# Forward substitution over all four batches at once, with wider PSUM and SBUF use, a shared exponential buffer, one-load reciprocals and an identity built on chip

A Trainium2 kernel in raw Bass, reviewed for correctness before it was run.

## The reference

~~~python
import numpy as np
import jax
import jax.numpy as jnp
def _softmax(x, axis=-1):
    return jax.nn.softmax(x, axis=axis)
def _gelu(x):
    return jax.nn.gelu(x, approximate=True)
def _silu(x):
    return jax.nn.silu(x)
def _sigmoid(x):
    return jax.nn.sigmoid(x)
def _layernorm(x, axis=-1, eps=1e-05):
    m = jnp.mean(x, axis=axis, keepdims=True)
    v = jnp.var(x, axis=axis, keepdims=True)
    return (x - m) / jnp.sqrt(v + eps)
def _scatter_add(tgt, idx, src, axis=0):
    return tgt.at[idx].add(src)
def _segment_sum(src, seg, n):
    return jax.ops.segment_sum(src, seg, n)
kernel_name = 'mk_adaln_d1_jaxref_r8_700f6c'
def setup_inputs(seed: int=0):
    np.random.seed(seed)
    _w = jnp.asarray
    def _L0_attn_setup():
        import jax, jax.numpy as jnp
        import numpy as np
        HID = 128
        NH = 16
        HD = HID // NH
        RD = int(HD * 0.25)
        B = 2
        S = 256
        ROPE_BASE = 10000.0
        def _rotary_tables(seq_len):
            inv_freq = 1.0 / ROPE_BASE ** (jnp.arange(0, RD, 2, dtype=jnp.float32) / RD)
            t = jnp.arange(seq_len, dtype=jnp.float32)
            freqs = jnp.outer(t, inv_freq)
            emb = jnp.concatenate([freqs, freqs], axis=-1)
            return (jnp.cos(emb)[None, None], jnp.sin(emb)[None, None])
        def _rotate_half(x):
            x1, x2 = jnp.split(x, 2, axis=-1)
            return jnp.concatenate([-x2, x1], axis=-1)
        key = jax.random.key(seed)
        ks = jax.random.split(key, 4)
        hidden_states = jax.random.normal(ks[0], (B, S, HID), jnp.float32)
        Wqkv = jax.random.normal(ks[1], (3 * HID, HID), jnp.float32) * HID ** (-0.5)
        bqkv = jnp.zeros((3 * HID,), jnp.float32)
        Wd = jax.random.normal(ks[2], (HID, HID), jnp.float32) * HID ** (-0.5)
        bd = jnp.zeros((HID,), jnp.float32)
        return {'hidden_states': hidden_states, 'Wqkv': Wqkv, 'bqkv': bqkv, 'Wd': Wd, 'bd': bd}
    _L0_attn_in = _L0_attn_setup()
    def _L0_ffn_setup():
        import jax, jax.numpy as jnp
        import numpy as np
        HID = 128
        INTER = 512
        RDIM = 128
        HEADS = 4
        NUM_EXPERTS = 2048
        NUM_KEYS = 128
        TOPK = 8
        B, T = (2, 256)
        key = jax.random.key(seed)
        ks = jax.random.split(key, 8)
        s = lambda fan_in: 1.0 / np.sqrt(fan_in)
        return {'hidden_states': jax.random.normal(ks[0], (B, T, HID), jnp.float32), 'Wq': jax.random.normal(ks[1], (HEADS * RDIM, HID), jnp.float32) * s(HID), 'keys': jax.random.normal(ks[2], (HEADS, NUM_KEYS, 2, RDIM // 2), jnp.float32) * s(RDIM // 2), 'down_embed': jax.random.normal(ks[3], (NUM_EXPERTS, HID), jnp.float32) * 0.02, 'up_embed': jax.random.normal(ks[4], (NUM_EXPERTS, HID), jnp.float32) * 0.02, 'Wg': jax.random.normal(ks[5], (INTER, HID), jnp.float32) * s(HID), 'Wu': jax.random.normal(ks[6], (INTER, HID), jnp.float32) * s(HID), 'Wd': jax.random.normal(ks[7], (HID, INTER), jnp.float32) * s(INTER)}
    _L0_ffn_in = _L0_ffn_setup()
    _L0_c = _w((lambda *s: np.random.randn(*s).astype(np.float32) * 0.05)(4, 128))
    _L0_wmod = _w((lambda *s: np.random.randn(*s).astype(np.float32) * 0.05)(128, 6 * 128) * 128 ** (-0.5))
    _d = {'L0_attn_hidden_states': _L0_attn_in['hidden_states'], 'L0_attn_Wqkv': _L0_attn_in['Wqkv'], 'L0_attn_bqkv': _L0_attn_in['bqkv'], 'L0_attn_Wd': _L0_attn_in['Wd'], 'L0_attn_bd': _L0_attn_in['bd'], 'L0_ffn_Wq': _L0_ffn_in['Wq'], 'L0_ffn_keys': _L0_ffn_in['keys'], 'L0_ffn_down_embed': _L0_ffn_in['down_embed'], 'L0_ffn_up_embed': _L0_ffn_in['up_embed'], 'L0_ffn_Wg': _L0_ffn_in['Wg'], 'L0_ffn_Wu': _L0_ffn_in['Wu'], 'L0_ffn_Wd': _L0_ffn_in['Wd'], 'L0_c': _L0_c, 'L0_wmod': _L0_wmod}
    _x0 = _d['L0_attn_hidden_states']
    _d['L0_attn_hidden_states'] = jax.random.normal(jax.random.fold_in(jax.random.key(seed), 1), (4, 1024, 128), dtype=_x0.dtype)
    del _x0
    return _d
def reference(L0_attn_hidden_states, L0_attn_Wqkv, L0_attn_bqkv, L0_attn_Wd, L0_attn_bd, L0_ffn_Wq, L0_ffn_keys, L0_ffn_down_embed, L0_ffn_up_embed, L0_ffn_Wg, L0_ffn_Wu, L0_ffn_Wd, L0_c, L0_wmod):
    def _L0_attn_ref(hidden_states, Wqkv, bqkv, Wd, bd):
        import jax, jax.numpy as jnp
        import numpy as np
        HID = 128
        NH = 16
        HD = HID // NH
        RD = int(HD * 0.25)
        B = 2
        S = 256
        ROPE_BASE = 10000.0
        def _rotary_tables(seq_len):
            inv_freq = 1.0 / ROPE_BASE ** (jnp.arange(0, RD, 2, dtype=jnp.float32) / RD)
            t = jnp.arange(seq_len, dtype=jnp.float32)
            freqs = jnp.outer(t, inv_freq)
            emb = jnp.concatenate([freqs, freqs], axis=-1)
            return (jnp.cos(emb)[None, None], jnp.sin(emb)[None, None])
        def _rotate_half(x):
            x1, x2 = jnp.split(x, 2, axis=-1)
            return jnp.concatenate([-x2, x1], axis=-1)
        b, s, _ = hidden_states.shape
        qkv = hidden_states @ Wqkv.T + bqkv
        qkv = qkv.reshape(b, s, 3, NH, HD).transpose(2, 0, 3, 1, 4)
        q, k, v = (qkv[0], qkv[1], qkv[2])
        cos, sin = _rotary_tables(s)
        q_rot, q_pass = (q[..., :RD], q[..., RD:])
        k_rot, k_pass = (k[..., :RD], k[..., RD:])
        q_rot = q_rot * cos + _rotate_half(q_rot) * sin
        k_rot = k_rot * cos + _rotate_half(k_rot) * sin
        q = jnp.concatenate([q_rot, q_pass], axis=-1)
        k = jnp.concatenate([k_rot, k_pass], axis=-1)
        scale = HD ** (-0.5)
        logits = jnp.einsum('bhqd,bhkd->bhqk', q, k) * scale
        causal_mask = jnp.triu(jnp.full((s, s), -jnp.inf, dtype=logits.dtype), 1)
        probs = jax.nn.softmax(logits + causal_mask, axis=-1)
        L = jnp.eye(s, dtype=probs.dtype) - jnp.tril(probs, -1)
        rhs = jnp.diagonal(probs, axis1=-2, axis2=-1)[..., None] * v
        A = jax.scipy.linalg.solve_triangular(L, rhs, lower=True)
        attn_output = A.transpose(0, 2, 1, 3).reshape(b, s, HID)
        return attn_output @ Wd.T + bd
    def _L0_ffn_ref(hidden_states, Wq, keys, down_embed, up_embed, Wg, Wu, Wd):
        import jax, jax.numpy as jnp
        import numpy as np
        HID = 128
        INTER = 512
        RDIM = 128
        HEADS = 4
        NUM_EXPERTS = 2048
        NUM_KEYS = 128
        TOPK = 8
        B, T = (2, 256)
        b, t, _ = hidden_states.shape
        q = hidden_states @ Wq.T
        q = q.reshape(b, t, 2, HEADS, RDIM // 2)
        q = jnp.transpose(q, (2, 0, 1, 3, 4))
        sim = jnp.einsum('pbthn,hkpn->pbthk', q, keys)
        sx, ix = jax.lax.top_k(sim[0], TOPK)
        sy, iy = jax.lax.top_k(sim[1], TOPK)
        all_scores = (sx[..., :, None] + sy[..., None, :]).reshape(b, t, HEADS, TOPK * TOPK)
        all_indices = (ix[..., :, None] * NUM_KEYS + iy[..., None, :]).reshape(b, t, HEADS, TOPK * TOPK)
        scores, pk = jax.lax.top_k(all_scores, TOPK)
        indices = jnp.take_along_axis(all_indices, pk, axis=-1)
        down = down_embed[indices]
        up = up_embed[indices]
        w = jnp.einsum('btd,bthkd->bthk', hidden_states, down)
        w = jax.nn.silu(w) * jax.nn.softmax(scores, axis=-1)
        experts_states = jnp.einsum('bthk,bthkd->btd', w, up)
        mlp = jax.nn.silu(hidden_states @ Wg.T) * (hidden_states @ Wu.T) @ Wd.T
        return mlp + experts_states
    x = L0_attn_hidden_states
    mod = (_silu(L0_c) @ L0_wmod).reshape(L0_c.shape[0], 6, 1, -1)
    sa, ca, ga, sb, cb, gb = (mod[:, 0], mod[:, 1], mod[:, 2], mod[:, 3], mod[:, 4], mod[:, 5])
    ga = (2 * (ga >= 0) - 1) * jnp.maximum(jnp.abs(ga), 0.25)
    gb = (2 * (gb >= 0) - 1) * jnp.maximum(jnp.abs(gb), 0.25)
    h = _layernorm(x, axis=-1) * (1 + ca) + sa
    x = x + ga * _L0_attn_ref(h, L0_attn_Wqkv, L0_attn_bqkv, L0_attn_Wd, L0_attn_bd)
    h = _layernorm(x, axis=-1) * (1 + cb) + sb
    x = x + gb * _L0_ffn_ref(h, L0_ffn_Wq, L0_ffn_keys, L0_ffn_down_embed, L0_ffn_up_embed, L0_ffn_Wg, L0_ffn_Wu, L0_ffn_Wd)
    return x
_drawn_inputs = setup_inputs
def setup_inputs(seed=0):
    import zlib
    import numpy as np
    out = dict(_drawn_inputs(seed))
    spreads = {'L0_attn_bqkv': (0.0, 0.1), 'L0_attn_bd': (0.0, 0.355)}
    factors = {'L0_ffn_Wq': 8.0, 'L0_ffn_keys': 8.0, 'L0_ffn_down_embed': 8.0, 'L0_ffn_up_embed': 8.0}
    for name, (base, spread) in spreads.items():
        noise = np.random.default_rng([zlib.crc32(name.encode()), seed]).standard_normal(out[name].shape)
        drawn = base * np.exp(spread * noise) if base else spread * noise
        out[name] = jnp.asarray(drawn.astype(out[name].dtype))
    for name, factor in factors.items():
        out[name] = (out[name] * factor).astype(out[name].dtype)
    return out
~~~

## The kernel before

This version passed the check below.

Parts that the change does not touch are left out, as marked.

~~~python
import concourse.bass as bass
from concourse import mybir
from contextlib import ExitStack
F32 = mybir.dt.float32
BF16 = mybir.dt.bfloat16
U32 = mybir.dt.uint32
ALU = mybir.AluOpType
ACT = mybir.ActivationFunctionType
AX = mybir.AxisListType
B, S, D = 4, 1024, 128
P = 128
NI = S // P
H, HD = 16, 8
G2 = H // 2
SCALE = HD ** -0.5
EPS = 1e-5
INTER, RH, NKEY, NEXP, TOPK = 512, 4, 128, 2048, 8
HALF = 64
NB = 32
NC = P // NB
KR = 48
SLOTS = RH * TOPK + 1
PIECE = SLOTS // 3
BIG = -1.0e30
C_ID, C_MASK, C_BONES = 0, P, 2 * P
C_COS = C_BONES + H
C_SIN = C_COS + S
C_EYE = C_SIN + S
C_DZ = C_EYE + NB * NB
C_IOTA = C_DZ + HD + 1
C_ALL = C_IOTA + TOPK
def constants():
    import numpy as np
    c = np.zeros((P, C_ALL), np.float32)
    c[:, C_ID:C_ID + P] = np.eye(P)
    c[:, C_MASK:C_MASK + P] = np.triu(np.full((P, P), BIG), 1)
    row = np.arange(P)
    hh, d, g2 = row // 64, row // 8 % 8, row % 8
    c[row, C_BONES + 2 * g2 + hh] = 1.0
    t = np.arange(S, dtype=np.float32)
    cos, sin = np.cos(t), np.sin(t)
    c[:, C_COS:C_COS + S] = np.where(d[:, None] < 2, cos[None], 1.0)
    c[:, C_SIN:C_SIN + S] = np.where(d[:, None] == 0, -sin[None], np.where(d[:, None] == 1, sin[None], 0.0))
    c[:, C_EYE:C_EYE + NB * NB] = np.eye(NB).reshape(1, -1)
    c[:, C_DZ + HD] = 1.0
    c[:, C_IOTA:C_IOTA + TOPK] = np.arange(TOPK)
    return c
def adaln_block(nc, x, wqkv, bqkv, wd, bd, wq, keys, down, up, wg, wu, wd2, cc, wmod, cst_in, out):
    ctx = ExitStack()
    with ctx:
        def sb(name, shape, dt=F32, at=ctx):
            return at.enter_context(nc.sbuf_tensor(name, shape, dt))
        def sem(name):
            return ctx.enter_context(nc.semaphore(name))
        def dram(name, shape, dt):
            return nc.dram_tensor(name, shape, dt, kind="Internal").ap()
        qs_d = dram("qs_d", [B, 2, KR, G2, S], BF16)
        ks_d = dram("ks_d", [B, 2, KR, G2, S], BF16)
        ed_d = dram("ed_d", [B, P, G2, 2, P], F32)
        rd_d = dram("rd_d", [B * H, P], F32)
        z_d = dram("z_d", [P, 2, NB, NB], F32)
        table = dram("table", [NEXP, 2 * D], F32)
        cst = sb("cst", [P, C_ALL])
        xs = sb("xs", [P, B, NI, D])
        mod = sb("mod", [P, B, 6, D])
        wT = sb("wT", [P, 24, D])
        bdrow = sb("bdrow", [1, D])
        ones1 = sb("ones1", [1, P])
        a_all = sb("a_all", [P, B, NI, H, HD + 1])
        ident = cst[:, C_ID:C_ID + P]
        pb = [ctx.enter_context(nc.psum_tensor(f"pb{i}", [P, 1024], F32)) for i in range(4)]
        names = ("w_in", "tab_in", "c_ready", "wt_ps", "wt_sb", "silu_c", "scb", "mod_ps", "mod_sb", "setup_dve", "pool_c",
# ... lines 73 to 75 left out
                 "m_ld", "kd_ld", "ke_ld", "ke2_ld", "q_ld", "rT_sb", "rn_ps", "max_lg", "max_red", "mx_ready", "mT_done", "qm_ready", "e_lg", "exp_done",
                 "av_done", "ed_masked", "ast_ready", "ast2_ready", "r_done", "r_evac", "ed_st", "a_ready",
                 "rd_ready", "rdT_ps", "rdT_sb", "rd_st", "x_ld", "r_ld", "es_ready", "z_ready", "z_st",
                 "vt_ld", "rr_ready", "px_done", "acur", "acc_done",
# ... lines 80 to 117 left out
        t1 = sb("t1", [P, S], at=prep)
        t2 = sb("t2", [P, S], at=prep)
        qf = sb("qf", [P, S], at=prep)
        kf = sb("kf", [P, S], at=prep)
        prod = sb("prod", [P, S], at=prep)
        qkp = sb("qkp", [P, 2, 3, S], BF16, at=prep)
        prep.close()
        qm = sb("qm", [P, G2, P], BF16, at=att)
        mraw = sb("mraw", [P, H, 2], at=att)
        mfin = sb("mfin", [P, H], at=att)
        esub = sb("esub", [P, B, H], at=att)
        es = sb("es", [P, B, H], at=att)
        et = sb("et", [P, 2, 8, P], at=att)
        ed = sb("ed", [P, G2, 2, P], at=att)
        ast = sb("ast", [P, NI - 1, H, HD + 1], at=att)
        rsb = sb("rsb", [P, B, H, HD + 1], at=att)
        rdn = sb("rdn", [P, B, H], at=att)
        rn = sb("rn", [P, B, H, HD], at=att)
        rdT = sb("rdT", [B * H, P], at=att)
        xb = sb("xb", [P, 2, NB, NB], at=att)
        rdb = sb("rdb", [P, 2, NB], at=att)
        zb = sb("zb", [P, 2, NB, NB], at=att)
        tb = sb("tb", [P, 2, NB, NB], at=att)
        edb = sb("edb", [P, 2, H, P], at=att)
        vtb = sb("vtb", [P, 2, H, NB], at=att)
        rts = sb("rts", [P, 4, P], at=att)
        rr = sb("rr", [P, 2, H, HD], at=att)
        acur = sb("acur", [P, 2, H, HD], at=att)
        att.close()
        ffn = ctx
        gbuf = sb("gbuf", [P, 2, SLOTS, 2 * D], at=ffn)
        pr = sb("pr", [P, PIECE, D], at=ffn)
        pu = sb("pu", [P, 2, PIECE, D], at=ffn)
        h2 = sb("h2", [P, 2, B, D], at=ffn)
        h2T = sb("h2T", [P, B, P], at=ffn)
        st2 = sb("st2", [P, B, 6], at=ffn)
        mv2 = sb("mv2", [P, B, 2], at=ffn)
        sd2 = sb("sd2t", [P, B], at=ffn)
        rs2 = sb("rs2", [P, B], at=ffn)
        sg = sb("sgt", [P, 2, 512], at=ffn)
        qT = sb("qT", [P, 4, B, P], at=ffn)
        sv = sb("sv", [P, 2, B, RH, TOPK], at=ffn)
        iv = sb("iv", [P, 2, B, RH, TOPK], U32, at=ffn)
        ivf = sb("ivf", [P, 2, B * RH, TOPK], at=ffn)
        scs = sb("scs", [P, B * RH, TOPK], at=ffn)
        pos = sb("pos", [P, B * RH, TOPK], U32, at=ffn)
        pab = sb("pab", [P, 2, B * RH * TOPK], U32, at=ffn)
        pabf = sb("pabf", [P, 2, B * RH * TOPK], at=ffn)
        isel = sb("isel", [P, 2, B * RH * TOPK], at=ffn)
        ef = sb("ef", [P, B * RH * TOPK], at=ffn)
        ei = sb("ei", [P, 2, B * RH * TOPK], U32, at=ffn)
        wsub = sb("wsub", [P, B * RH, TOPK], at=ffn)
        wex = sb("wex", [P, B * RH, TOPK], at=ffn)
        wsum = sb("wsum", [P, B * RH], at=ffn)
        wrs = sb("wrs", [P, B * RH], at=ffn)
        coef = sb("coef", [P, 2, B, SLOTS], at=ffn)
        wd_s = sb("wd_s", [P, SLOTS], at=ffn)
        ws = sb("ws", [P, SLOTS], at=ffn)
        wc = sb("wc", [P, 2, SLOTS], at=ffn)
        ot = sb("ot", [P, 2, D], at=ffn)
        tf = sg[:, 0, :].rearrange("p (b d) -> p b d", b=B)
        ac = sg[:, 1, :].rearrange("p (b d) -> p b d", b=B)
        aT = qT[:, 0, :, :]
        hid = cst[:, C_COS:C_COS + INTER * B].rearrange("p (c b n) -> p c b n", c=4, b=B)
        allsc = cst[:, C_EYE:C_EYE + B * RH * TOPK * TOPK].rearrange("p (m a c) -> p m a c", a=TOPK, c=TOPK)
        oh = cst[:, C_EYE:C_EYE + B * RH * TOPK * TOPK].rearrange("p (m a) -> p m a", a=TOPK)
        print("sbuf left", nc.sbuf_bytes_remaining)
        def chunks_before(i):
            return 4 * sum(2 * (j + 1) for j in range(i))
        def chunk(i, b, n):
            return chunks_before(i) + b * (2 * (i + 1)) + n
        def mcount(i):
            return H * (1 if i < 4 else 2)
        def mlg(i, b, n):
            return 4 * sum(mcount(j) for j in range(i)) + b * mcount(i) + n
        def off(i, b, n):
            return 4 * sum(2 * j for j in range(i)) + b * (2 * i) + n
        def blocks(i, n):
            res = []
            for k in range(4):
                for hh in range(2):
                    g2, j = (4 * n + k, i) if n < 2 else (4 * (n % 2) + k, (n - 2) // 2)
                    res.append((hh * 4 + k, g2, hh, j))
            return res
        rT = pb[3][:, 0:512].rearrange("p (g n) -> p g n", g=4)
        rback = pb[3][:, 512:1024].rearrange("p (g q d) -> p g q d", g=4, q=4)
        px = [t.rearrange("p (h d) -> p h d", h=H) for t in (pb[3][:, 512:640], pb[1][:, 0:128])]
        pacc = [t.rearrange("p (h d) -> p h d", h=H) for t in (pb[1][:, 512:640], pb[2][:, 0:128])]
        gathered, out_st = ("gathered_even", "gathered_odd"), ("out_even", "out_odd")
        def run_units(eng, unit):
            with eng.Fori(0, NI // 2 - 1) as two:
                unit(2 * two, 0, True)
                unit(2 * two + 1, 1, True)
            unit(NI - 2, 0, True)
            unit(NI - 1, 1, False)
        block = ctx.enter_context(nc.Block())
        NSETUP_IN = [0]
        @block.sync
        def _(sp):
            w = s["w_in"]
            def ld(dst, src):
                sp.dma_start(dst, src).then_inc(w, 16)
                NSETUP_IN[0] += 1
            ld(cst[:, :], cst_in)
            ld(wnat[:, 0:3, :], wqkv.rearrange("(t p) d -> p t d", p=P))
            ld(wnat[:, 3, :], wd)
# ... lines 224 to 270 left out
            for n, (i, b) in enumerate(steps):
# ... lines 272 to 279 left out
                sp.wait_ge(s["ed_masked"], n + 1)
                sp.dma_start(ed_d[b], ed[:, :, :, :]).then_inc(s["ed_st"], 16)
                sp.wait_ge(s["ed_st"], 16 * (n + 2))
                for c in range(NC):
                    sp.dma_start(xb[b * 32 + c * 8:b * 32 + c * 8 + 8, :, :, :],
                                 ed_d[b, c * NB:(c + 1) * NB, :, :, c * NB:(c + 1) * NB].rearrange("j g e i -> g e j i")
                                 ).then_inc(s["x_ld"], 16)
                if after:
                    if ia:
                        sp.wait_ge(s["e_lg"], chunk(i, b, 2 + 2 * min(ha, i) - 1) + 1)
                        load_ke(*after, 0)
                    if n + 2 < len(steps):
                        sp.wait_ge(s["mx_ready"], n + 2)
                        load_km(*steps[n + 2])
                    if ia > ha:
                        sp.wait_ge(s["e_lg"], chunk(i, b, 2 * (i + 1) - 1) + 1)
                        load_ke(*after, 1)
                if b == B - 1:
                    sp.wait_ge(s["rdT_sb"], i + 1)
                    sp.dma_start(rd_d, rdT[:, :]).then_inc(s["rd_st"], 16)
                    sp.wait_ge(s["rd_st"], 16 * (i + 1))
                    rv = rd_d.rearrange("(b g e) (c n) -> b c g e n", b=B, e=2, c=NC)
                    for bb in range(B):
                        for c in range(NC):
                            sp.dma_start(rdb[bb * 32 + c * 8:bb * 32 + c * 8 + 8, :, :], rv[bb, c]).then_inc(s["r_ld"], 16)
                    sp.wait_ge(s["z_ready"], i + 1)
                    sp.dma_start(z_d, zb[:, :, :, :]).then_inc(s["z_st"], 16)
                    sp.wait_ge(s["z_st"], 16 * (i + 1))
                    zv = z_d.rearrange("(b c g) e k i -> b c k (g e) i", b=B, c=NC)
                    for pair in range(B // 2):
                        sp.wait_ge(s["a_ready"], 4 * i + 2 * pair + 1)
                        for m in range(2):
                            sp.dma_start(edb[:, m, :, :], ed_d[2 * pair + m].rearrange("j g e i -> j (g e) i")).then_inc(s["vt_ld"], 16)
                            for c in range(NC):
                                sp.dma_start(vtb[c * NB:(c + 1) * NB, m, :, :], zv[2 * pair + m, c]).then_inc(s["vt_ld"], 16)
            sp.wait_ge(s["tab_in"], 32)
            sp.wait_ge(s["pool_c"], 2)
            for w in range(2):
                sp.dma_start(gbuf[:, w, SLOTS - 1, :], table[NEXP - 1:NEXP, :].broadcast_to([P, 2 * D])).then_inc(s["tab_in"], 16)
            sp.sem_inc(s["out_even"], 16)
            sp.sem_inc(s["out_odd"], 16)
            with sp.Fori(0, NI) as i:
                for t in range(B):
                    sp.wait_ge(s["out_ready"], 4 * i + t + 1)
                    sp.dma_start(out[t, bass.ds(i * P, P), :], ot[:, t % 2, :]).then_inc(s[out_st[t % 2]], 16)
            for w in range(2):
                sp.wait_ge(s[out_st[w]], 16 * (B * NI // 2 + 1))
        @block.gpsimd
        def _(g):
# ... lines 329 to 333 left out
            nc.gpsimd.memset(mx[:, :, :], 0.0).then_inc(s["c_ready"], 1)
            nc.gpsimd.memset(a_all[:, :, :, :, :], 1.0).then_inc(s["c_ready"], 1)
            g.wait_ge(s["c_ready"], 7)
            g.sem_inc(s["pool_c"], 1)
            zero = g.to_reg(0.0)
            last_gathered = g.to_reg(NEXP - 2)
            for i in range(NI):
                half = (i + 1) // 2
                with g.Fori(0, B) as b:
                    step = 4 * i + b
                    if i:
                        g.wait_ge(s["a_ready"], 4 * i + 1)
                        g.wait_ge(s["av_done"], off(i, b, 0) - 2 * (i - half) + 2)
                        nc.gpsimd.tensor_copy(ast[:, 0:half, :, :], a_all[:, b, 0:half, :, :]).then_inc(s["ast_ready"], 1)
                        if i > half:
                            wait_alone(g, "r_done", step, "passed_pool")
                            nc.gpsimd.tensor_copy(ast[:, half:i, :, :], a_all[:, b, half:i, :, :]).then_inc(s["ast2_ready"], 1)
                    wait_alone(g, "exp_done", chunk(i, b, 1) + 1 + 2, "passed_pool")
                    nc.gpsimd.affine_select(out=ed[:, :, :, :], in_=ed[:, :, :, :], compare_op=ALU.is_ge, fill=zero, base=0,
                                            pattern=[[0, 2], [0, G2], [1, P]], channel_multiplier=-1).then_inc(s["ed_masked"], 1)
            g.wait_ge(s["a_ready"], 4 * NI + 1)
            nc.gpsimd.memset(gbuf[:, :, :, :], 0.0).then_inc(s["pool_c"], 1)
            g.wait_ge(s["tab_in"], 64)
# ... lines 357 to 367 left out
        def _(a):
            a.wait_ge(s["w_in"], 16 * NSETUP_IN[0])
            nc.scalar.activation(sc[:, :], cT[:, :], ACT.Silu).then_inc(s["silu_c"], 1)
            for n in range(6):
                a.wait_ge(s["wt_ps"], n + 1)
                nc.scalar.activation(wT[:, 4 * n:4 * n + 4, :], pb[n % 4][:, 0:512].rearrange("p (t d) -> p t d", d=D), ACT.Copy).then_inc(s["wt_sb"], 1)
            with a.Fori(0, B) as b:
                a.wait_ge(s["var_ready"], b + 1)
                nc.scalar.activation(sd[:, :], rs[:, :], ACT.Sqrt).then_inc(s["sd_ready"], 1)
                a.wait_ge(s["hT_ps"], b + 1)
                nc.scalar.activation(hT[:, :], pb[0][:, :], ACT.Copy).then_inc(s["hT_sb"], 1)
                a.wait_ge(s["v_ps"], b + 1)
                nc.scalar.activation(v_all[:, b, :, :, :].rearrange("p i h d -> p (i h d)"), pb[0][:, :], ACT.Copy).then_inc(s["v_sb"], 1)
                a.wait_ge(s["ld_ps"], b + 1)
                nc.scalar.activation(ldg[:, b, :, :].rearrange("p i h -> p (i h)"), pb[3][:, 0:NI * H], ACT.Copy).then_inc(s["ld_sb"], 1)
            a.sem_inc(s["exp_done"], 2)
            def exps(i, b):
                step = 4 * i + b
                for n in range(2 * (i + 1)):
                    a.wait_ge(s["e_lg"], chunk(i, b, n) + 1)
                    src = pb[1 + n % 2][:, :].rearrange("p (e k i) -> p e k i", e=2, k=4)
                    if n < 2:
                        if n == 0:
                            a.wait_ge(s["ed_st"], 16 * (step + 1))
                        dst = ed[:, 4 * n:4 * n + 4, :, :].rearrange("p k e i -> p e k i")
                    else:
                        a.wait_ge(s["av_done"], off(i, b, n - 2) + 1)
                        dst = et[:, n % 2, :, :].rearrange("p (e k) i -> p e k i", e=2)
                    nc.scalar.activation(dst, src, ACT.Exp, scale=SCALE).then_inc(s["exp_done"], 1)
                a.wait_ge(s["r_done"], step + 1)
                nc.scalar.activation(rts[:, :, :].rearrange("p g n -> p (g n)"), pb[3][:, 0:512], ACT.Copy).then_inc(s["rT_sb"], 1)
            for i in range(NI):
                with a.Fori(0, B - 1) as b:
                    exps(i, b)
                a.wait_ge(s["mx_ready"], 4 * (i + 1))
                nc.scalar.activation(es[:, :, :], esub[:, :, :], ACT.Exp, scale=SCALE).then_inc(s["es_ready"], 1)
                exps(i, B - 1)
                with a.Fori(0, B // 2) as pair:
                    for c in range(NC):
                        rows = slice(c * NB, (c + 1) * NB)
                        for m in range(2):
                            n = 8 * (2 * i + pair) + 2 * c + m
                            a.wait_ge(s["px_done"], n + 1)
                            if c == 0:
                                a.wait_ge(s["a_ready"], 4 * i + 2 * pair + 1)
                            nc.scalar.activation(acur[rows, m, :, :], px[m][rows, :, :], ACT.Copy).then_inc(s["acur"], 1)
            def nothing(k):
                pass
            def attention_out(i, between):
                nc.scalar.activation(ac.rearrange("p b (h d) -> p b h d", d=HD), a_all[:, :, i, :, 0:HD], ACT.Copy).then_inc(s["ac_ready"], 1)
                between(0)
                a.wait_ge(s["at_ps"], i + 1)
                nc.scalar.activation(aT.rearrange("p b n -> p (b n)"), pb[0][:, 0:512], ACT.Copy).then_inc(s["at_sb"], 1)
                between(1)
                a.wait_ge(s["var2"], i + 1)
                nc.scalar.activation(sd2[:, :], rs2[:, :], ACT.Sqrt).then_inc(s["sd2"], 1)
                between(2)
                a.wait_ge(s["h2T_ps"], i + 1)
                nc.scalar.activation(h2T[:, :, :].rearrange("p b n -> p (b n)"), pb[0][:, 0:512], ACT.Copy).then_inc(s["h2T_sb"], 1)
            def gates_queries(i, between):
                for c in range(4):
# ... lines 429 to 434 left out
                for c in range(4):
                    a.wait_ge(s["q_ps"], 4 * i + c + 1)
                    nc.scalar.activation(qT[:, c, :, :].rearrange("p b n -> p (b n)"), pb[0][:, (c % 2) * 512:(c % 2) * 512 + 512], ACT.Copy).then_inc(s["q_sb"], 1)
            def selection(i, between):
                for k in range(3):
# ... lines 440 to 460 left out
            a.sem_inc(s["g_free"], 2)
            a.wait_ge(s["a_ready"], 4 * NI + 1)
            attention_out(0, nothing)
            gates_queries(0, nothing)
# ... lines 465 to 467 left out
        def _(pe):
# ... lines 469 to 478 left out
            for b in range(B):
                if b:
                    pe.wait_ge(s["mod_sb"], b)
                mm(pb[0][:, 0:512], scb[:, b, :], wm[:, 0:512], start=True, stop=True)
                mm(pb[0][:, 512:768], scb[:, b, :], wm[:, 512:768], start=True, stop=True).then_inc(s["mod_ps"], 1)
            pe.wait_ge(s["c_ready"], 7)
            pe.wait_ge(s["setup_dve"], 1)
# ... lines 486 to 536 left out
            def attend(i, b, after):
# ... lines 538 to 582 left out
                multiply(0)
                multiply(1).then_inc(s["r_done"], 1)
                pe.wait_ge(s["rT_sb"], step + 1)
                if i:
                    pe.wait_ge(s["r_evac"], step)
                for g4 in range(4):
                    last = mm(pb[3][:, 512 + g4 * P:512 + (g4 + 1) * P], rts[:, g4, :], ident, start=True, stop=True)
                last.then_inc(s["rn_ps"], 1)
            for _ in max_units(0, 0):
                pass
            turn_maxima(0, 0)
            for i in range(NI):
                with pe.Fori(0, B - 1) as b:
                    attend(i, b, (i, b + 1))
                attend(i, B - 1, (i + 1, 0) if i < NI - 1 else None)
                pe.wait_ge(s["rd_ready"], i + 1)
                mm(pb[1][0:B * H, 0:P], rdn[:, :, :].rearrange("p b h -> p (b h)"), ident, start=True, stop=True).then_inc(s["rdT_ps"], 1)
                with pe.Fori(0, B // 2) as pair:
                    two = 2 * i + pair
                    pe.wait_ge(s["vt_ld"], 2 * 16 * 5 * (two + 1))
                    for c in range(NC):
                        rows = slice(c * NB, (c + 1) * NB)
                        for m in range(2):
                            wait_alone(pe, "rr_ready", 8 * two + 2 * c + m + 1, "passed_pe")
                            for h in range(H):
                                last = mm(px[m][rows, h, :], vtb[rows, m, h, :], rr[rows, m, h, :], start=True, stop=True, skip_group_check=True)
                            last.then_inc(s["px_done"], 1)
                        if c < NC - 1:
                            for m in range(2):
                                wait_alone(pe, "acur", 8 * two + 2 * c + m + 1, "passed_pe")
                                for h in range(H):
                                    for to in range(c + 1, NC):
                                        last = mm(pacc[m][to * NB:(to + 1) * NB, h, :], edb[rows, m, h, to * NB:(to + 1) * NB],
                                                  acur[rows, m, h, :], start=(c == 0 and h == 0), stop=True, skip_group_check=True)
                                last.then_inc(s["acc_done"], 1)
                pe.wait_ge(s["acur"], 16 * (i + 1))
            pe.sem_inc(s["pu_used"], 2)
            def nothing(k):
                pass
            def attention_out(i, u, between):
                pe.wait_ge(s["ac_ready"], i + 1)
                for t in range(B):
                    last = mm(pb[0][:, t * P:(t + 1) * P], ac[:, t, :], ident, start=True, stop=True)
                last.then_inc(s["at_ps"], 1)
                between(0)
                pe.wait_ge(s["at_sb"], i + 1)
                for t in range(B):
                    mm(pb[0][:, 512 + t * P:512 + (t + 1) * P], aT[:, t, :], wT[:, 3, :], start=True, stop=False)
                    last = mm(pb[0][:, 512 + t * P:512 + (t + 1) * P], ones1[0:1, :], bdrow[0:1, :], start=False, stop=True)
                last.then_inc(s["y_ps"], 1)
                between(1)
# ... lines 634 to 638 left out
            def gates_queries(i, u, between):
                pe.wait_ge(s["h2T_sb"], i + 1)
                hx = h2T[:, :, :].rearrange("p b n -> p (b n)")
                for c in range(4):
                    if c >= 2:
                        pe.wait_ge(s["act"], 4 * i + c - 1)
                    mm(pb[1 + c % 2][:, 0:512], wT[:, 8 + c, :], hx, start=True, stop=True)
                    mm(pb[1 + c % 2][:, 512:1024], wT[:, 12 + c, :], hx, start=True, stop=True).then_inc(s["gu_ps"], 1)
                    if c:
                        between(c - 1)
                for c in range(4):
                    if c >= 2:
                        pe.wait_ge(s["q_sb"], 4 * i + c - 1)
                    mm(pb[0][:, (c % 2) * 512:(c % 2) * 512 + 512], wT[:, 4 + c, :], hx, start=True, stop=True).then_inc(s["q_ps"], 1)
            def selection(i, u, between):
                pe.wait_ge(s["act"], 4 * i + 4)
# ... lines 655 to 690 left out
        def _(v):
            V = nc.vector
            n = [0]
            def lk(ins):
                link(v, ins, s["dve"], n)
            def restart():
                v.sem_clear(s["dve"])
                n[0] = 0
# ... lines 699 to 718 left out
            v.wait_ge(s["silu_c"], 1)
            V.tensor_copy(scb[:, :, :], sc[:, :].unsqueeze(2).broadcast_to([P, B, P])).then_inc(s["scb"], 1)
            for b in range(B):
                v.wait_ge(s["mod_ps"], b + 1)
# ... lines 723 to 734 left out
            with v.Fori(0, B) as b:
# ... lines 736 to 743 left out
                v.wait_ge(s["dve"], n[0])
                V.tensor_scalar(rs[:, :], mv[:, :, 1], EPS, None, ALU.add).then_inc(s["var_ready"], 1)
                v.wait_ge(s["sd_ready"], b + 1)
                lk(V.reciprocal(rs[:, :], sd[:, :]))
                for t in range(NI):
                    V.tensor_scalar(hn[:, t, :], xs[:, b, t, :], mv[:, t, 0:1], rs[:, t:t + 1], ALU.subtract, ALU.mult).then_inc(s["dve"], 1)
                n[0] += NI
                v.wait_ge(s["dve"], n[0])
                lk(V.tensor_tensor(hn[:, :, :], hn[:, :, :], mod[:, b, 1:2, :].broadcast_to([P, NI, D]), ALU.mult))
                V.tensor_tensor(hn[:, :, :], hn[:, :, :], mod[:, b, 0:1, :].broadcast_to([P, NI, D]), ALU.add).then_inc(s["h_ready"], 1)
                for qk, res in ((0, qf), (1, kf)):
                    v.wait_ge(s["proj"], 2 * b + qk + 1)
                    V.scalar_tensor_tensor(t1[:, :], pb[1][:, :], bcol[:, 2 * qk:2 * qk + 1], cst[:, C_COS:C_COS + S], ALU.add, ALU.mult).then_inc(s["dve"], 1)
                    V.scalar_tensor_tensor(t2[:, :], pb[2][:, :], bcol[:, 2 * qk + 1:2 * qk + 2], cst[:, C_SIN:C_SIN + S], ALU.add, ALU.mult).then_inc(s["dve"], 1)
                    n[0] += 2
                    v.wait_ge(s["dve"], n[0])
# ... lines 760 to 765 left out
                    v.wait_ge(s["parts"], 2 * b + qk + 1)
                V.tensor_tensor(prod[:, :], qf[:, :], kf[:, :], ALU.mult).then_inc(s["prod_ready"], 1)
                v.wait_ge(s["ld_ps"], b + 1)
                v.wait_ge(s["parts_st"], 16 * 24 * (b + 1))
# ... lines 770 to 774 left out
            def maxima(i, b):
# ... lines 776 to 795 left out
                lk(V.tensor_tensor(eb, lb, mrow[:, :, :, KR], ALU.add))
                V.tensor_tensor(eb, eb, mrow[:, :, :, KR + 1], ALU.add).then_inc(s["mx_ready"], 1)
            def shifted_queries(i, b):
                v.wait_ge(s["mT_done"], 4 * i + b + 1)
                V.tensor_tensor(qm[:, :, :].rearrange("p g n -> p (g n)"), qa[:, :, :].rearrange("p g n -> p (g n)"), pb[0][:, :], ALU.add).then_inc(s["qm_ready"], 1)
            def attend_dve(i, b, after):
                restart()
# ... lines 803 to 805 left out
                v.wait_ge(s["rn_ps"], 4 * i + b + 1)
                V.tensor_copy(rsb[:, b, :, :].rearrange("p (g q) d -> p g q d", g=4), rback[:, :, :, 0:HD + 1]).then_inc(s["r_evac"], 1)
            maxima(0, 0)
            shifted_queries(0, 0)
            for i in range(NI):
                with v.Fori(0, B - 1) as b:
                    attend_dve(i, b, (i, b + 1))
                attend_dve(i, B - 1, (i + 1, 0) if i < NI - 1 else None)
                restart()
                v.wait_ge(s["r_evac"], 4 * (i + 1))
                V.reciprocal(rdn[:, :, :], rsb[:, :, :, HD]).then_inc(s["rd_ready"], 1)
                v.wait_ge(s["es_ready"], i + 1)
                v.wait_ge(s["rd_ready"], i + 1)
                v.wait_ge(s["rdT_ps"], i + 1)
                V.tensor_copy(rdT[:, :], pb[1][0:B * H, 0:P]).then_inc(s["rdT_sb"], 1)
                lk(V.tensor_tensor(rn[:, :, :, :], v_all[:, :, i, :, :], es[:, :, :].unsqueeze(3).broadcast_to([P, B, H, HD]), ALU.mult))
                lk(V.tensor_tensor(rn[:, :, :, :], rn[:, :, :, :], rsb[:, :, :, 0:HD], ALU.add))
                lk(V.tensor_tensor(rn[:, :, :, :], rn[:, :, :, :], rdn[:, :, :].unsqueeze(3).broadcast_to([P, B, H, HD]), ALU.mult))
                if i:
                    v.wait_ge(s["z_st"], 16 * i)
                for e in range(2):
                    lk(V.tensor_copy(zb[:, e, :, :].rearrange("p k i -> p (k i)"), cst[:, C_EYE:C_EYE + NB * NB]))
                v.wait_ge(s["x_ld"], 16 * 16 * (i + 1))
                v.wait_ge(s["r_ld"], 16 * 16 * (i + 1))
                lk(V.tensor_tensor(xb[:, :, :, :], xb[:, :, :, :], rdb[:, :, :].unsqueeze(2).broadcast_to([P, 2, NB, NB]), ALU.mult))
                for j in range(NB - 1):
                    w, u = NB - 1 - j, j + 1
                    lk(V.tensor_tensor(tb[:, :, 0:u, 0:w], xb[:, :, j:j + 1, u:].broadcast_to([P, 2, u, w]),
                                       zb[:, :, 0:u, j:j + 1].broadcast_to([P, 2, u, w]), ALU.mult))
                    ins = V.tensor_tensor(zb[:, :, 0:u, u:], zb[:, :, 0:u, u:], tb[:, :, 0:u, 0:w], ALU.add)
                    if j < NB - 2:
                        lk(ins)
                    else:
                        ins.then_inc(s["z_ready"], 1)
                with v.Fori(0, B // 2) as pair:
                    two = 2 * i + pair
                    restart()
                    for c in range(NC):
                        rows = slice(c * NB, (c + 1) * NB)
                        for m in range(2):
                            b = 2 * pair + m
                            if c == 0:
                                V.tensor_copy(rr[rows, m, :, :], rn[rows, b, :, :]).then_inc(s["rr_ready"], 1)
                            else:
                                v.wait_ge(s["acc_done"], 6 * two + 2 * (c - 1) + m + 1)
                                lk(V.tensor_tensor(rr[rows, m, :, :], pacc[m][rows, :, :], rdn[rows, b, :].unsqueeze(2).broadcast_to([NB, H, HD]), ALU.mult))
                                V.tensor_tensor(rr[rows, m, :, :], rr[rows, m, :, :], rn[rows, b, :, :], ALU.add).then_inc(s["rr_ready"], 1)
                    for m in range(2):
                        v.wait_ge(s["acur"], 8 * two + 7 + m)
                        V.tensor_copy(a_all[:, 2 * pair + m, i, :, 0:HD], acur[:, m, :, :]).then_inc(s["a_ready"], 1)
            def attention_out(i, u):
                v.wait_ge(s["y_ps"], i + 1)
                lk(V.tensor_tensor(tf, pb[0][:, 512:1024].rearrange("p (b d) -> p b d", b=B), mod[:, :, 2, :], ALU.mult))
                lk(V.tensor_tensor(xs[:, :, i, :], xs[:, :, i, :], tf, ALU.add))
                for t in range(B):
                    V.bn_stats(st2[:, t, :], xs[:, t, i, :]).then_inc(s["dve"], 1)
                n[0] += B
                v.wait_ge(s["dve"], n[0])
                for t in range(B):
                    V.bn_aggr(mv2[:, t, :], st2[:, t, :]).then_inc(s["dve"], 1)
                n[0] += B
                v.wait_ge(s["dve"], n[0])
                V.tensor_scalar(rs2[:, :], mv2[:, :, 1], EPS, None, ALU.add).then_inc(s["var2"], 1)
                v.wait_ge(s["sd2"], i + 1)
                lk(V.reciprocal(rs2[:, :], sd2[:, :]))
                for t in range(B):
                    V.tensor_scalar(h2[:, u, t, :], xs[:, t, i, :], mv2[:, t, 0:1], rs2[:, t:t + 1], ALU.subtract, ALU.mult).then_inc(s["dve"], 1)
                n[0] += B
                v.wait_ge(s["dve"], n[0])
                lk(V.tensor_tensor(h2[:, u, :, :], h2[:, u, :, :], mod[:, :, 4, :], ALU.mult))
                V.tensor_tensor(h2[:, u, :, :], h2[:, u, :, :], mod[:, :, 3, :], ALU.add).then_inc(s["h2_ready"], 1)
            def gates(i, u):
                for c in range(4):
                    v.wait_ge(s["sg"], 4 * i + c + 1)
                    V.tensor_tensor(hid[:, c, :, :].rearrange("p b n -> p (b n)"), sg[:, c % 2, :], pb[1 + c % 2][:, 512:1024], ALU.mult).then_inc(s["act"], 1)
            def selection(i, u):
                for t in range(B):
# ... lines 883 to 895 left out
                TH = B * RH
# ... lines 897 to 900 left out
                for m in range(TH):
                    V.max(scs[:, m, :], allsc[:, m].rearrange("p a c -> p (a c)")).then_inc(s["dve"], 1)
                n[0] += TH
                v.wait_ge(s["dve"], n[0])
                for m in range(TH):
                    V.max_index(pos[:, m, :], scs[:, m, :], allsc[:, m].rearrange("p a c -> p (a c)")).then_inc(s["dve"], 1)
                n[0] += TH
                v.wait_ge(s["dve"], n[0])
                V.tensor_tensor(wsub[:, :, :], scs[:, :, :], scs[:, :, 0:1].broadcast_to([P, TH, TOPK]), ALU.subtract).then_inc(s["sub_ready"], 1)
                pf = pos[:, :, :].rearrange("p m k -> p (m k)")
                lk(V.tensor_scalar(pab[:, 0, :], pf, 3, None, ALU.logical_shift_right))
# ... lines 912 to 933 left out
            def finish(i, t):
                v.wait_ge(s["pu_used"], 3 * (4 * i + t) + 5)
                v.wait_ge(s[out_st[t % 2]], 16 * (2 * i + t // 2 + 1))
                lk(V.tensor_tensor(ot[:, t % 2, :], pb[3][:, (t % 2) * 512:(t % 2) * 512 + D], mod[:, t, 5, :], ALU.mult))
                V.tensor_tensor(ot[:, t % 2, :], ot[:, t % 2, :], xs[:, t, i, :], ALU.add).then_inc(s["out_ready"], 1)
            def unit(i, u, more):
                if u == 0:
                    restart()
                for t in range(B):
# ... lines 943 to 951 left out
                    v.wait_ge(s["silu_w"], 4 * i + t + 1)
                    V.tensor_tensor(wc[:, t % 2, :], ws[:, :], coef[:, u, t, :], ALU.mult).then_inc(s["wc_ready"], 1)
                    if t:
                        finish(i, t - 1)
# ... lines 956 to 963 left out
def kernel(**inputs):
# ... lines 965 to 972 left out
    args = [nc.dram_tensor(n, a.shape, mybir.dt.from_np(a.dtype), kind="ExternalInput").ap() for n, a in arrays.items()]
    args.append(nc.dram_tensor("out", (B, S, D), F32, kind="ExternalOutput").ap())
# ... lines 975 to 978 left out
~~~

## The change

The blockwise triangular solve ran over two pairs of batches in a hardware loop. It now takes all four batches through each 32-row step together, so the engines have four independent chains to overlap. Each batch gets its own PSUM tensor for `px` and `pacc`. The exponential buffers `et` and `ed` are merged into `etd`, which serves as the second half of the block buffer once attention for the row block is over. The reciprocal table is stored in the layout its reader wants, so one load replaces sixteen, and the identity constant is dropped in favour of memsets to make room.

~~~diff
--- before.py
+++ after.py
@@ -24,10 +24,9 @@
 BIG = -1.0e30
 C_ID, C_MASK, C_BONES = 0, P, 2 * P
 C_COS = C_BONES + H
 C_SIN = C_COS + S
-C_EYE = C_SIN + S
-C_DZ = C_EYE + NB * NB
+C_DZ = C_SIN + S
 C_IOTA = C_DZ + HD + 1
 C_ALL = C_IOTA + TOPK
 def constants():
     import numpy as np
@@ -40,9 +39,8 @@
     t = np.arange(S, dtype=np.float32)
     cos, sin = np.cos(t), np.sin(t)
     c[:, C_COS:C_COS + S] = np.where(d[:, None] < 2, cos[None], 1.0)
     c[:, C_SIN:C_SIN + S] = np.where(d[:, None] == 0, -sin[None], np.where(d[:, None] == 1, sin[None], 0.0))
-    c[:, C_EYE:C_EYE + NB * NB] = np.eye(NB).reshape(1, -1)
     c[:, C_DZ + HD] = 1.0
     c[:, C_IOTA:C_IOTA + TOPK] = np.arange(TOPK)
     return c
 def adaln_block(nc, x, wqkv, bqkv, wd, bd, wq, keys, down, up, wg, wu, wd2, cc, wmod, cst_in, out):
@@ -56,9 +54,9 @@
             return nc.dram_tensor(name, shape, dt, kind="Internal").ap()
         qs_d = dram("qs_d", [B, 2, KR, G2, S], BF16)
         ks_d = dram("ks_d", [B, 2, KR, G2, S], BF16)
         ed_d = dram("ed_d", [B, P, G2, 2, P], F32)
-        rd_d = dram("rd_d", [B * H, P], F32)
+        rd_d = dram("rd_d", [B, NC, H, NB], F32)
         z_d = dram("z_d", [P, 2, NB, NB], F32)
         table = dram("table", [NEXP, 2 * D], F32)
         cst = sb("cst", [P, C_ALL])
         xs = sb("xs", [P, B, NI, D])
@@ -126,10 +124,11 @@
         mraw = sb("mraw", [P, H, 2], at=att)
         mfin = sb("mfin", [P, H], at=att)
         esub = sb("esub", [P, B, H], at=att)
         es = sb("es", [P, B, H], at=att)
-        et = sb("et", [P, 2, 8, P], at=att)
-        ed = sb("ed", [P, G2, 2, P], at=att)
+        etd = sb("etd", [P, 2, H, P], at=att)
+        et = etd[:, 0, :, :].rearrange("p (u k) i -> p u k i", u=2)
+        ed = etd[:, 1, :, :].rearrange("p (g e) i -> p g e i", e=2)
         ast = sb("ast", [P, NI - 1, H, HD + 1], at=att)
         rsb = sb("rsb", [P, B, H, HD + 1], at=att)
         rdn = sb("rdn", [P, B, H], at=att)
         rn = sb("rn", [P, B, H, HD], at=att)
@@ -138,12 +137,12 @@
         rdb = sb("rdb", [P, 2, NB], at=att)
         zb = sb("zb", [P, 2, NB, NB], at=att)
         tb = sb("tb", [P, 2, NB, NB], at=att)
         edb = sb("edb", [P, 2, H, P], at=att)
-        vtb = sb("vtb", [P, 2, H, NB], at=att)
+        vtb = sb("vtb", [P, B, H, NB], at=att)
         rts = sb("rts", [P, 4, P], at=att)
-        rr = sb("rr", [P, 2, H, HD], at=att)
-        acur = sb("acur", [P, 2, H, HD], at=att)
+        rr = sb("rr", [P, B, H, HD], at=att)
+        acur = sb("acur", [P, B, H, HD], at=att)
         att.close()
         ffn = ctx
         gbuf = sb("gbuf", [P, 2, SLOTS, 2 * D], at=ffn)
         pr = sb("pr", [P, PIECE, D], at=ffn)
@@ -174,14 +173,15 @@
         wd_s = sb("wd_s", [P, SLOTS], at=ffn)
         ws = sb("ws", [P, SLOTS], at=ffn)
         wc = sb("wc", [P, 2, SLOTS], at=ffn)
         ot = sb("ot", [P, 2, D], at=ffn)
+        grid = sb("grid", [P, B * RH * TOPK * TOPK], at=ffn)
         tf = sg[:, 0, :].rearrange("p (b d) -> p b d", b=B)
         ac = sg[:, 1, :].rearrange("p (b d) -> p b d", b=B)
         aT = qT[:, 0, :, :]
         hid = cst[:, C_COS:C_COS + INTER * B].rearrange("p (c b n) -> p c b n", c=4, b=B)
-        allsc = cst[:, C_EYE:C_EYE + B * RH * TOPK * TOPK].rearrange("p (m a c) -> p m a c", a=TOPK, c=TOPK)
-        oh = cst[:, C_EYE:C_EYE + B * RH * TOPK * TOPK].rearrange("p (m a) -> p m a", a=TOPK)
+        allsc = grid[:, :].rearrange("p (m a c) -> p m a c", a=TOPK, c=TOPK)
+        oh = grid[:, :].rearrange("p (m a) -> p m a", a=TOPK)
         print("sbuf left", nc.sbuf_bytes_remaining)
         def chunks_before(i):
             return 4 * sum(2 * (j + 1) for j in range(i))
         def chunk(i, b, n):
@@ -200,10 +200,10 @@
                     res.append((hh * 4 + k, g2, hh, j))
             return res
         rT = pb[3][:, 0:512].rearrange("p (g n) -> p g n", g=4)
         rback = pb[3][:, 512:1024].rearrange("p (g q d) -> p g q d", g=4, q=4)
-        px = [t.rearrange("p (h d) -> p h d", h=H) for t in (pb[3][:, 512:640], pb[1][:, 0:128])]
-        pacc = [t.rearrange("p (h d) -> p h d", h=H) for t in (pb[1][:, 512:640], pb[2][:, 0:128])]
+        px = [t[:, 512:640].rearrange("p (h d) -> p h d", h=H) for t in pb]
+        pacc = [t[:, 0:128].rearrange("p (h d) -> p h d", h=H) for t in pb]
         gathered, out_st = ("gathered_even", "gathered_odd"), ("out_even", "out_odd")
         def run_units(eng, unit):
             with eng.Fori(0, NI // 2 - 1) as two:
                 unit(2 * two, 0, True)
@@ -295,24 +295,23 @@
                         sp.wait_ge(s["e_lg"], chunk(i, b, 2 * (i + 1) - 1) + 1)
                         load_ke(*after, 1)
                 if b == B - 1:
                     sp.wait_ge(s["rdT_sb"], i + 1)
-                    sp.dma_start(rd_d, rdT[:, :]).then_inc(s["rd_st"], 16)
-                    sp.wait_ge(s["rd_st"], 16 * (i + 1))
-                    rv = rd_d.rearrange("(b g e) (c n) -> b c g e n", b=B, e=2, c=NC)
                     for bb in range(B):
-                        for c in range(NC):
-                            sp.dma_start(rdb[bb * 32 + c * 8:bb * 32 + c * 8 + 8, :, :], rv[bb, c]).then_inc(s["r_ld"], 16)
+                        sp.dma_start(rd_d[bb].rearrange("c h n -> h c n"), rdT[bb * H:(bb + 1) * H, :].rearrange("h (c n) -> h c n", c=NC)).then_inc(s["rd_st"], 16)
+                    sp.wait_ge(s["rd_st"], 16 * B * (i + 1))
+                    sp.dma_start(rdb[:, :, :].rearrange("p e n -> p (e n)"), rd_d.rearrange("b c (g e) n -> (b c g) (e n)", e=2)).then_inc(s["r_ld"], 16)
+                    sp.wait_ge(s["a_ready"], 4 * i + 1)
+                    sp.wait_ge(s["r_done"], 4 * (i + 1))
+                    for bb in range(B):
+                        sp.dma_start((edb if bb < 2 else etd)[:, bb % 2, :, :], ed_d[bb].rearrange("j g e i -> j (g e) i")).then_inc(s["vt_ld"], 16)
                     sp.wait_ge(s["z_ready"], i + 1)
                     sp.dma_start(z_d, zb[:, :, :, :]).then_inc(s["z_st"], 16)
                     sp.wait_ge(s["z_st"], 16 * (i + 1))
                     zv = z_d.rearrange("(b c g) e k i -> b c k (g e) i", b=B, c=NC)
-                    for pair in range(B // 2):
-                        sp.wait_ge(s["a_ready"], 4 * i + 2 * pair + 1)
-                        for m in range(2):
-                            sp.dma_start(edb[:, m, :, :], ed_d[2 * pair + m].rearrange("j g e i -> j (g e) i")).then_inc(s["vt_ld"], 16)
-                            for c in range(NC):
-                                sp.dma_start(vtb[c * NB:(c + 1) * NB, m, :, :], zv[2 * pair + m, c]).then_inc(s["vt_ld"], 16)
+                    for bb in range(B):
+                        for c in range(NC):
+                            sp.dma_start(vtb[c * NB:(c + 1) * NB, bb, :, :], zv[bb, c]).then_inc(s["vt_ld"], 16)
             sp.wait_ge(s["tab_in"], 32)
             sp.wait_ge(s["pool_c"], 2)
             for w in range(2):
                 sp.dma_start(gbuf[:, w, SLOTS - 1, :], table[NEXP - 1:NEXP, :].broadcast_to([P, 2 * D])).then_inc(s["tab_in"], 16)
@@ -401,17 +400,15 @@
                     exps(i, b)
                 a.wait_ge(s["mx_ready"], 4 * (i + 1))
                 nc.scalar.activation(es[:, :, :], esub[:, :, :], ACT.Exp, scale=SCALE).then_inc(s["es_ready"], 1)
                 exps(i, B - 1)
-                with a.Fori(0, B // 2) as pair:
-                    for c in range(NC):
-                        rows = slice(c * NB, (c + 1) * NB)
-                        for m in range(2):
-                            n = 8 * (2 * i + pair) + 2 * c + m
-                            a.wait_ge(s["px_done"], n + 1)
-                            if c == 0:
-                                a.wait_ge(s["a_ready"], 4 * i + 2 * pair + 1)
-                            nc.scalar.activation(acur[rows, m, :, :], px[m][rows, :, :], ACT.Copy).then_inc(s["acur"], 1)
+                for c in range(NC):
+                    rows = slice(c * NB, (c + 1) * NB)
+                    for m in range(B):
+                        a.wait_ge(s["px_done"], 16 * i + 4 * c + m + 1)
+                        if c == 0:
+                            a.wait_ge(s["a_ready"], 4 * i + 1)
+                        nc.scalar.activation(acur[rows, m, :, :], px[m][rows, :, :], ACT.Copy).then_inc(s["acur"], 1)
             def nothing(k):
                 pass
             def attention_out(i, between):
                 nc.scalar.activation(ac.rearrange("p b (h d) -> p b h d", d=HD), a_all[:, :, i, :, 0:HD], ACT.Copy).then_inc(s["ac_ready"], 1)
@@ -596,26 +593,24 @@
                     attend(i, b, (i, b + 1))
                 attend(i, B - 1, (i + 1, 0) if i < NI - 1 else None)
                 pe.wait_ge(s["rd_ready"], i + 1)
                 mm(pb[1][0:B * H, 0:P], rdn[:, :, :].rearrange("p b h -> p (b h)"), ident, start=True, stop=True).then_inc(s["rdT_ps"], 1)
-                with pe.Fori(0, B // 2) as pair:
-                    two = 2 * i + pair
-                    pe.wait_ge(s["vt_ld"], 2 * 16 * 5 * (two + 1))
-                    for c in range(NC):
-                        rows = slice(c * NB, (c + 1) * NB)
-                        for m in range(2):
-                            wait_alone(pe, "rr_ready", 8 * two + 2 * c + m + 1, "passed_pe")
+                pe.wait_ge(s["vt_ld"], 16 * (B + B * NC) * (i + 1))
+                for c in range(NC):
+                    rows = slice(c * NB, (c + 1) * NB)
+                    for m in range(B):
+                        wait_alone(pe, "rr_ready", 16 * i + 4 * c + m + 1, "passed_pe")
+                        for h in range(H):
+                            last = mm(px[m][rows, h, :], vtb[rows, m, h, :], rr[rows, m, h, :], start=True, stop=True, skip_group_check=True)
+                        last.then_inc(s["px_done"], 1)
+                    if c < NC - 1:
+                        for m in range(B):
+                            wait_alone(pe, "acur", 16 * i + 4 * c + m + 1, "passed_pe")
                             for h in range(H):
-                                last = mm(px[m][rows, h, :], vtb[rows, m, h, :], rr[rows, m, h, :], start=True, stop=True, skip_group_check=True)
-                            last.then_inc(s["px_done"], 1)
-                        if c < NC - 1:
-                            for m in range(2):
-                                wait_alone(pe, "acur", 8 * two + 2 * c + m + 1, "passed_pe")
-                                for h in range(H):
-                                    for to in range(c + 1, NC):
-                                        last = mm(pacc[m][to * NB:(to + 1) * NB, h, :], edb[rows, m, h, to * NB:(to + 1) * NB],
-                                                  acur[rows, m, h, :], start=(c == 0 and h == 0), stop=True, skip_group_check=True)
-                                last.then_inc(s["acc_done"], 1)
+                                for to in range(c + 1, NC):
+                                    last = mm(pacc[m][to * NB:(to + 1) * NB, h, :], (edb if m < 2 else etd)[rows, m % 2, h, to * NB:(to + 1) * NB],
+                                              acur[rows, m, h, :], start=(c == 0 and h == 0), stop=True, skip_group_check=True)
+                            last.then_inc(s["acc_done"], 1)
                 pe.wait_ge(s["acur"], 16 * (i + 1))
             pe.sem_inc(s["pu_used"], 2)
             def nothing(k):
                 pass
@@ -822,12 +817,13 @@
                 lk(V.tensor_tensor(rn[:, :, :, :], rn[:, :, :, :], rsb[:, :, :, 0:HD], ALU.add))
                 lk(V.tensor_tensor(rn[:, :, :, :], rn[:, :, :, :], rdn[:, :, :].unsqueeze(3).broadcast_to([P, B, H, HD]), ALU.mult))
                 if i:
                     v.wait_ge(s["z_st"], 16 * i)
+                lk(V.memset(zb[:, :, :, :], 0.0))
                 for e in range(2):
-                    lk(V.tensor_copy(zb[:, e, :, :].rearrange("p k i -> p (k i)"), cst[:, C_EYE:C_EYE + NB * NB]))
+                    lk(V.memset(zb[:, e, :, :].rearrange("p k i -> p (k i)")[:, 0:NB * NB:NB + 1], 1.0))
                 v.wait_ge(s["x_ld"], 16 * 16 * (i + 1))
-                v.wait_ge(s["r_ld"], 16 * 16 * (i + 1))
+                v.wait_ge(s["r_ld"], 16 * (i + 1))
                 lk(V.tensor_tensor(xb[:, :, :, :], xb[:, :, :, :], rdb[:, :, :].unsqueeze(2).broadcast_to([P, 2, NB, NB]), ALU.mult))
                 for j in range(NB - 1):
                     w, u = NB - 1 - j, j + 1
                     lk(V.tensor_tensor(tb[:, :, 0:u, 0:w], xb[:, :, j:j + 1, u:].broadcast_to([P, 2, u, w]),
@@ -836,24 +832,21 @@
                     if j < NB - 2:
                         lk(ins)
                     else:
                         ins.then_inc(s["z_ready"], 1)
-                with v.Fori(0, B // 2) as pair:
-                    two = 2 * i + pair
-                    restart()
-                    for c in range(NC):
-                        rows = slice(c * NB, (c + 1) * NB)
-                        for m in range(2):
-                            b = 2 * pair + m
-                            if c == 0:
-                                V.tensor_copy(rr[rows, m, :, :], rn[rows, b, :, :]).then_inc(s["rr_ready"], 1)
-                            else:
-                                v.wait_ge(s["acc_done"], 6 * two + 2 * (c - 1) + m + 1)
-                                lk(V.tensor_tensor(rr[rows, m, :, :], pacc[m][rows, :, :], rdn[rows, b, :].unsqueeze(2).broadcast_to([NB, H, HD]), ALU.mult))
-                                V.tensor_tensor(rr[rows, m, :, :], rr[rows, m, :, :], rn[rows, b, :, :], ALU.add).then_inc(s["rr_ready"], 1)
-                    for m in range(2):
-                        v.wait_ge(s["acur"], 8 * two + 7 + m)
-                        V.tensor_copy(a_all[:, 2 * pair + m, i, :, 0:HD], acur[:, m, :, :]).then_inc(s["a_ready"], 1)
+                restart()
+                for c in range(NC):
+                    rows = slice(c * NB, (c + 1) * NB)
+                    for b in range(B):
+                        if c == 0:
+                            V.tensor_copy(rr[rows, b, :, :], rn[rows, b, :, :]).then_inc(s["rr_ready"], 1)
+                        else:
+                            v.wait_ge(s["acc_done"], 12 * i + 4 * (c - 1) + b + 1)
+                            lk(V.tensor_tensor(rr[rows, b, :, :], pacc[b][rows, :, :], rdn[rows, b, :].unsqueeze(2).broadcast_to([NB, H, HD]), ALU.mult))
+                            V.tensor_tensor(rr[rows, b, :, :], rr[rows, b, :, :], rn[rows, b, :, :], ALU.add).then_inc(s["rr_ready"], 1)
+                for b in range(B):
+                    v.wait_ge(s["acur"], 16 * i + 13 + b)
+                    V.tensor_copy(a_all[:, b, i, :, 0:HD], acur[:, b, :, :]).then_inc(s["a_ready"], 1)
             def attention_out(i, u):
                 v.wait_ge(s["y_ps"], i + 1)
                 lk(V.tensor_tensor(tf, pb[0][:, 512:1024].rearrange("p (b d) -> p b d", b=B), mod[:, :, 2, :], ALU.mult))
                 lk(V.tensor_tensor(xs[:, :, i, :], xs[:, :, i, :], tf, ALU.add))
~~~

## The check

The check is the build for the chip, then a run in the instruction-level simulator with its race detector on. The run must end, and the outputs must be finite and agree with the reference within bounds. The ways it can end:

A. it passes
B. a data race: two accesses to the same memory (SBUF, PSUM or DRAM) that nothing orders, a PSUM bank conflict among them
C. a semaphore race: a wait that different increments can meet, or an increment or clear that is not ordered with a wait and can change what the wait sees
D. deadlock or hang: instructions wait on each other for ever, whether the build finds the cycle, the simulator stops, or the run times out
E. NaN or inf turns up in an output or on the way
F. wrong values: finite, but they differ from the reference by more than the check allows
G. a read of memory that was never written or still holds another tile's data, or an access out of bounds
H. the build refuses the kernel: no space, an operand or instruction that the hardware rules do not allow, or a check of the builder such as low-precision accumulation
I. the chip stops the program with an error

## The review, before the run

**PSUM.** Each `pb[m]` spans two banks. `px[m]` is columns 512:640 (second bank) and `pacc[m]` is columns 0:128 (first bank), so the four batches use eight distinct banks. Prior contents:
- `pb[1]`, `pb[2]` held logits, and their exps are consumed before `r_done`.
- `rdT` in `pb[1]` is read before `rdT_sb`. SP waits on that before the loads behind PE's `vt_ld` wait.
- `pb[3]` low is covered by `rT_sb`, and high by `r_evac` then `rd_ready`.
- `pb[0]` is new here. DVE's `shifted_queries` for the next row block reads all of it, and PE then writes `px[0]` with no wait on `qm_ready`. The order rests on DVE program order: that read precedes the `r_evac` copy, many linked operations and `rr_ready`, on which PE does wait. It holds if a later DVE completion implies the earlier ones. This place deserves the least trust.

For the next trip, `pe.wait_ge(s["acur"], 16 * (i + 1))` covers ACT's reads of `px`. The `rr_ready` waits at c=3 cover DVE's reads of `pacc`.

**Written bits.** `start=(c == 0 and h == 0)` runs for every `to`, so each quadrant is cleared by its own first matmul. Later heads overwrite and later c accumulate. `pacc[3]` leaves finite values in `rT` rows that the products may not write. The identity matmul multiplies those rows by zero for the columns that are read.

**Counts per i.**
- `rr_ready`, `px_done` and `acur` gain 16 each, at index 16i+4c+m+1.
- `acc_done` gains 12, at 12i+4(c-1)+b+1.
- DVE's final waits are 16i+13+b, the c=3 copies.
- `vt_ld` gains 16·(4+16)=320, which PE waits for.
- `rd_st` gains 64 and `r_ld` gains 16, and both waits match.

Waits on semaphores shared by several DMAs ask for the full total.

**`etd` reuse.** Before loading, SP has passed `ed_masked` and `ed_st` for the last step, and then waits `r_done` 4(i+1). Pool, the outgoing DMA and PE are therefore finished with it. ACT writes it again only after the c=3 `px_done`. That follows `rr_ready`, which follows DVE's `acc_done` waits, so the block reads are over. The slices keep the old shapes: [P,2,8,P] and [P,8,2,P].

**`edb`, `vtb`, `rr`, `acur`.** SP and ACT wait `a_ready` 4i+1, meaning all four results of the previous i are out. DVE rewrites `rr` after `acur` reached 16(i+1).

**DRAM.** `rd_d[b,c,h,n]` read as "(b c g) (e n)" lands on partition 32b+8c+g, as before. The next store follows `rdT_sb`, which follows DVE's `r_ld` wait. `z_d` is rewritten only after `a_ready`, hence after PE's `vt_ld` wait. `ed_d` is rewritten only after the next exp, also behind it.

**Deadlock.** SP issues `r_ld` before its new waits. `a_ready` 4i+1 belongs to earlier work, and `r_done` is already implied by `rdT_sb`. `z_ready` needs `x_ld` and `r_ld`, both already issued, and for i > 0 the previous row block's `z_st`, which SP has already passed. No cycle.

**Identity.** `0:NB*NB:NB+1` gives 0, 33, …, 1023, which is 32 elements. The zero and one memsets are linked through `dve` and come after `z_st`. A stepped slice whose length is not a multiple of the step depends on the builder.

**Constants and grid.** `hid` takes 2048 columns from `C_COS` and ends exactly at `C_DZ`. `grid` holds 1024 words for both views. It overlays attention memory, but DVE writes it only after the last `acur` wait. The visible parts do not read it before writing.

**Space.** `cst` shrinks by 4 KiB. `vtb` grows 4 KiB, and `rr` and `acur` 1 KiB each, so the attention phase grows 2 KiB net. Not every allocation is visible and the total looks close to the limit, so a refusal for space is possible. The feed-forward phase is unchanged in total.

**Numerics.** The arithmetic per batch is the same.

Chances: A 0.79, B 0.08, C 0.02, D 0.01, E 0.01, F 0.02, G 0.01, H 0.05, I 0.01

Forecast: A

## The result

The version passed the check.

## Which parts matter

Each of these was run through the same check:

- the change without its part at lines 204 to 304 (from `px = [t.rearrange("p (h d) -> p h d", h=H) for t in (pb[3][:, 512:640]`) of the kernel before: was refused by the build ("ValueError: Input dims and shape must have the same length. input_dims = [["b", "g", "e"], ["c", "n"]], input_shape = [4, 4, 16, 32] /   line 966, in kernel: adaln_block(nc, *args) /   line 215, in adaln_block: @block.sync")
- the change without its part at lines 309 to 413 (from `for pair in range(B // 2):`) of the kernel before: deadlocked ("DeadlockException: Deadlock detected! / simulate(): machine quiescent with 17 timeline(s) still parked — deadlock: /   core 0 I-15951: parked on SemWait { wait: SyncWait { sync_type: semaphore, id: 161, ant_name: Some("acc_done"), wait_mode: sem_ge_imm, wait_value: Some(1), wait_reg: None }, receive_overhead_ns: 7 }")

## Why

**The hand-over from SP to PE.** PE starts the solve at `pe.wait_ge(s["vt_ld"], 16 * (B + B * NC) * (i + 1))`, which is 320 per row block. SP supplies it with four block loads and sixteen `vtb` loads, and between them SP waits only for `z_ready` and `z_st`. Both come from work done before the solve, so the whole 320 can arrive before any batch is finished.

The run without the part at lines 309 to 413 shows what this depends on. That run keeps the old SP pair loop next to the new PE wait.
- In code order for i = 0, the four new block loads give 64.
- The old loop then passes `a_ready` 1 for pair 0 and adds ten loads, making 224.
- SP next stops at `a_ready` 3 for pair 1, and PE still needs 320.
- DVE makes its c = 0 copies of `rr`, then stops at `acc_done` 1, which is the first such wait (i = 0, c = 1, b = 0). The tool prints exactly that wait.

DVE waits for PE, PE waits for SP, and SP waits for an `a_ready` that DVE raises only after its `acc_done` waits. The old ACT loop was restored in the same run. It would still have copied the first `px` and let `acc_done` reach 1, so the SP half explains the stop. Only the `acc_done` line is printed; the other links come from the code.

**The reciprocal table.** `rd_d` is now `[B, NC, H, NB]`, stored per batch through `rearrange("c h n -> h c n")` and read once as `"(b c g) (e n)"`. That places batch b, block c, pair g on partition 32b+8c+g, as before. With the old SP lines kept, the build refused the two-dimensional pattern on shape [4, 4, 16, 32]. That run shows the declaration and its users must move together. Because it was refused, it says nothing about the `px` and `pacc` placement reverted with it.

**Counts in the solve.** `rr_ready`, `px_done` and `acur` rise by 16 per i, and `acc_done` by 12. DVE's last wait, `16 * i + 13 + b`, is the c = 3 copy of batch b. One less would let `a_all` take rows 96 to 127 before ACT wrote them (not run). An `acc_done` base of 16i would ask for 17 at i = 1, where PE can reach only 16 without DVE's next `rr` (not run).

**PSUM.** `t[:, 512:640]` and `t[:, 0:128]` lie in different banks of each `pb`, giving eight banks. `start=(c == 0 and h == 0)` clears each written quadrant once per `pacc` bank in each row block, so later blocks add up.

**`etd`.** SP loads batches 2 and 3 after `ed_masked`, `ed_st` and `r_done`. ACT's next exps come after its last `px_done` wait, which follows PE's block reads in PE order.

**Not settled.** The reuse of `pb[0]` for `px[0]` was accepted, but no run isolates it and the DVE lines that read it are partly left out. The `r_done` and `a_ready` waits before the block loads seem implied by `rdT_sb` through DVE and PE order; whether they are needed is not run. The merge into `etd`, the memset identity and the separate `grid` were not removed alone, and the figure that the code prints for the SBUF left over is not shown here.

## On a chip

Nothing shown ran on a chip. The PSUM page of the Trainium skill says that two engines in one bank and quadrant at once raise an error and spoil data, so the bank plan for `px` and `pacc` depends on the semaphores holding under real timing too. The code's whole-quadrant output slices fit that page's measured written-bit rule, but a simulator pass does not measure it.

## The review in hindsight

The forecast was right. The step that a run bears on most directly was the count "`vt_ld` gains 16·(4+16)=320, which PE waits for", taken with the finding that SP's remaining waits need no result of the current solve. The deadlocked run fits this from the other side: by the code, SP could supply only 224 before an `a_ready` that the solve itself produces.

The review also mapped the new `rd_d` layout to partition 32b+8c+g, the place where the other run was refused once the old readers stayed.

It named `pb[0]` as the least trusted place and left it on DVE order: "It holds if a later DVE completion implies the earlier ones." The pass agrees, but no run isolates that step, so the order was accepted by the detector, perhaps also through lines left out, rather than proved by the review. The doubts about the stepped slice and the space were fair to leave open, and the pass closed both.

## What to carry to other kernels

When a loop over groups becomes one pass, add up what the loader can deliver before it needs any result of that pass, and compare it with the consumer's first wait. Here a loader left in pairs gave 224 against 320 and the machine stopped. When a DRAM scratch tensor changes shape, change every store and load pattern with it. Here the build refused at an old load pattern whose number of dimensions no longer fitted; an old pattern that still fits the new shape may build and address the wrong places.
